# A change to a kernel

A Trainium2 kernel in Tile. Each change is traced through the code before it is run; then its result is given, and at the end why.

## The inputs

From the reference program:

~~~python
kernel_name = 'mk_conv_preact_d2_conv_nchw384_25aa02'
def setup_inputs(seed: int = 0):
    np.random.seed(seed)
    _w = jnp.asarray
    def _rec_inputs():
        import jax
        import jax.numpy as jnp
        _gk = jax.random.key(seed)
        x = -0.0001538 + 1 * jax.random.normal(jax.random.fold_in(_gk, 1), (4, 384, 64, 64), jnp.float32)
        return x
    x = _rec_inputs()
    def _L0_conv_setup():
        import jax, jax.numpy as jnp
        import numpy as np
        DIM = 384
        D_STATE = 16
        D_CONV = 4
        EXPAND = 2
        D_INNER = EXPAND * DIM
        DT_RANK = DIM // 16
        B_SZ, H_SP, W_SP = (4, 64, 64)
        def _silu(v):
            return v * jax.nn.sigmoid(v)
        key = jax.random.key(seed)
        ks = jax.random.split(key, 12)
        s = lambda k, shape, scale: jax.random.normal(k, shape, dtype=jnp.float32) * scale
        x = jax.random.normal(ks[0], (B_SZ, DIM, H_SP, W_SP), dtype=jnp.float32)
        inputs = {'x': x, 'ln_w': jnp.ones((DIM,), jnp.float32), 'ln_b': jnp.zeros((DIM,), jnp.float32), 'in_proj_w': s(ks[1], (2 * D_INNER, DIM), DIM ** (-0.5)), 'conv_w': s(ks[2], (D_INNER, 1, D_CONV), D_CONV ** (-0.5)), 'conv_b': s(ks[3], (D_INNER,), 0.02), 'x_proj_w': s(ks[4], (DT_RANK + 2 * D_STATE, D_INNER), D_INNER ** (-0.5)), 'dt_w': s(ks[5], (D_INNER, DT_RANK), DT_RANK ** (-0.5)), 'dt_b': s(ks[6], (D_INNER,), 0.5) - 4.0, 'A_log': jnp.log(jnp.broadcast_to(jnp.arange(1, D_STATE + 1, dtype=jnp.float32), (D_INNER, D_STATE))), 'D': jnp.ones((D_INNER,), jnp.float32), 'out_proj_w': s(ks[7], (DIM, D_INNER), D_INNER ** (-0.5))}
        return inputs
    _L0_conv_all = _L0_conv_setup()
    _L0_conv_in = {k: v for k, v in _L0_conv_all.items() if k in ('ln_w', 'ln_b', 'in_proj_w', 'conv_w', 'conv_b', 'x_proj_w', 'dt_w', 'dt_b', 'A_log', 'D', 'out_proj_w', )}
    del _L0_conv_all
    def _L1_conv_setup():
        import jax, jax.numpy as jnp
        import numpy as np
        K, P, S, HEADS = (3, 1, 2, 12)
        key = jax.random.key(seed)
        ks = jax.random.split(key, 6)
        B, C, H, W = (8, 384, 64, 64)
        k4h = K ** 4 * HEADS
        return {'x': jax.random.normal(ks[0], (B, C, H, W), jnp.float32), 'attn_w': jax.random.normal(ks[1], (k4h, C), jnp.float32) * 0.02, 'attn_b': jnp.zeros((k4h,), jnp.float32), 'conv_w': jax.random.normal(ks[2], (K * K * C, C), jnp.float32) * np.sqrt(2.0 / (K * K * C)), 'proj_w': jax.random.normal(ks[3], (C, C), jnp.float32) * 0.02, 'proj_b': jnp.zeros((C,), jnp.float32)}
    _L1_conv_all = _L1_conv_setup()
    _L1_conv_in = {k: v for k, v in _L1_conv_all.items() if k in ('attn_w', 'attn_b', 'conv_w', 'proj_w', 'proj_b', )}
    del _L1_conv_all
    return {
        "x": x,
        "L0_conv_ln_w": _L0_conv_in["ln_w"],
        "L0_conv_ln_b": _L0_conv_in["ln_b"],
        "L0_conv_in_proj_w": _L0_conv_in["in_proj_w"],
        "L0_conv_conv_w": _L0_conv_in["conv_w"],
        "L0_conv_conv_b": _L0_conv_in["conv_b"],
        "L0_conv_x_proj_w": _L0_conv_in["x_proj_w"],
        "L0_conv_dt_w": _L0_conv_in["dt_w"],
        "L0_conv_dt_b": _L0_conv_in["dt_b"],
        "L0_conv_A_log": _L0_conv_in["A_log"],
        "L0_conv_D": _L0_conv_in["D"],
        "L0_conv_out_proj_w": _L0_conv_in["out_proj_w"],
        "L1_conv_attn_w": _L1_conv_in["attn_w"],
        "L1_conv_attn_b": _L1_conv_in["attn_b"],
        "L1_conv_conv_w": _L1_conv_in["conv_w"],
        "L1_conv_proj_w": _L1_conv_in["proj_w"],
        "L1_conv_proj_b": _L1_conv_in["proj_b"],
    }
~~~

## The kernel

This version passes the check below. Parts that the changes do not touch are left out, as marked.

~~~python
from contextlib import ExitStack
import concourse.bass as bass
import concourse.tile as tile
from concourse import mybir
from concourse._compat import with_exitstack
F32 = mybir.dt.float32
AF = mybir.ActivationFunctionType
ALU = mybir.AluOpType
AX = mybir.AxisListType
P = 128
C = 384
NCB = C // P
DI = 768
NJ = DI // P
NS = 16
RK = 24
KC = 4
TM = 241
CG = 32
NQ = DI // CG
NG = NS // 4
HEADS = 12
HD = C // HEADS
KK = 9
GW = 11
EXP_LN = "natural_log_exp_and_others"
class InOrder:
    def __init__(self, tc, engine):
        self.tc = tc
        self.engine = engine
    def __getattr__(self, name):
        issue = getattr(self.engine, name)
        def call(*args, **kwargs):
            return self.tc.keep_in_program_order(issue(*args, **kwargs))
        return call
def group_norm_coeffs(pe, ve, ae, gp, small, psum, blk12, mhalf, st, sc, bi):
    mv = small.tile([P, NCB, 2], F32, tag="mv", name="mv")
    neg = small.tile([P, 1], F32, tag="mg", name="neg")
    dev = small.tile([P, NCB], F32, tag="dev", name="dev")
    for cb in range(NCB):
        ve.bn_aggr(mv[:, cb, :], st[cb])
    yield False
    ps = psum.tile([P, 2, TM], F32, tag="mm", name="pm")
    for cb in range(NCB):
        pe.matmul(ps[:, 0, 0:1], blk12, mv[:, cb, 0:1], start=(cb == 0), stop=(cb == NCB - 1))
    yield True
    ae.mul(neg, ps[:, 0, 0:1], -1.0)
    ae.activation(dev, mv[:, :, 0], AF.Square, bias=neg)
    yield False
    ps = psum.tile([P, 2, TM], F32, tag="mm", name="pv")
    for cb in range(NCB):
        pe.matmul(ps[:, 0, 0:1], blk12, mv[:, cb, 1:2], start=(cb == 0), stop=False)
    for cb in range(NCB):
        pe.matmul(ps[:, 0, 0:1], blk12, dev[:, cb : cb + 1], start=False, stop=(cb == NCB - 1))
    yield True
    ve.tensor_scalar_add(sc, ps[:, 0, 0:1], 1e-5)
    gp.tensor_tensor(sc, sc, mhalf[:, 0:1], ALU.pow)
    yield False
    ae.mul(bi, neg, sc)
@with_exitstack
def mamba_layer(ctx, tc, x, w, x1, sc1, bi1, consts, behind):
    nc = tc.nc
    B, _, L = x.shape
    blk12, ident, eps, one = consts
    pe, ve, ae, gp, sp = (
        InOrder(tc, e) for e in (nc.tensor, nc.vector, nc.scalar, nc.gpsimd, nc.sync)
    )
    wp = ctx.enter_context(tc.tile_pool(name="wp", bufs=1))
    small = ctx.enter_context(tc.tile_pool(name="small", bufs=2))
    io = ctx.enter_context(tc.tile_pool(name="io", bufs=2))
    fronts = ExitStack()
    wf = fronts.enter_context(tc.tile_pool(name="wf", bufs=1, side="right"))
    iof = fronts.enter_context(tc.tile_pool(name="iof", bufs=3, side="right"))
    front = fronts.enter_context(tc.tile_pool(name="front", bufs=1, side="right"))
    cross = ctx.enter_context(tc.tile_pool(name="cross", bufs=2))
    rep = ctx.enter_context(tc.tile_pool(name="rep", bufs=3))
    scan = ctx.enter_context(tc.tile_pool(name="scan", bufs=5))
    dram = ctx.enter_context(tc.tile_pool(name="dscr", bufs=3, space=bass.MemoryType.DRAM))
    pmm = ctx.enter_context(tc.tile_pool(name="pmm", bufs=2, space=bass.MemoryType.PSUM))
    pbb = ctx.enter_context(tc.tile_pool(name="pbb", bufs=1, space=bass.MemoryType.PSUM))
    pda = ctx.enter_context(tc.tile_pool(name="pda", bufs=1, space=bass.MemoryType.PSUM))
    py = ctx.enter_context(tc.tile_pool(name="py", bufs=1, space=bass.MemoryType.PSUM))
    def load(name, shape, pool=wp):
        t = pool.tile(shape, F32, tag=name, name=name)
        sp.dma_start(t, w[name])
        return t
    mhalf = wp.tile([P, 2], F32, tag="mhalf", name="mhalf")
    gp.memset(mhalf, -0.5)
    XT = 256
    XS = 512
    NX = L // XS
    coeffs = {}
    xstats = {}
    def x_load(b, i):
        n, cb = divmod(i, NCB)
        if i == 0:
            xstats[b] = small.tile([P, NCB, NX, 6], F32, tag="xst", name="xst", bufs=1)
        xs = iof.tile([P, NCB, XT], F32, tag="xt", name="xs").rearrange("p cb l -> p (cb l)")[:, :XS]
        sp.dma_start(xs, x[b, :, n * XS : (n + 1) * XS].rearrange("(p cb) l -> p cb l", cb=NCB)[:, cb])
        return xs
    def x_stat(b, i, xs):
        n, cb = divmod(i, NCB)
        ve.bn_stats(xstats[b][:, cb, n, :], xs)
    norms = []
    def x_coeffs(b):
        st = [xstats[b][:, cb].rearrange("p a s -> p (a s)") for cb in range(NCB)]
        sc = small.tile([P, 1], F32, tag="sc0", name="sc0")
        bi = small.tile([P, 1], F32, tag="bi0", name="bi0")
        avs = small.tile([P, P], F32, tag="avs", name="avs")
        bc = small.tile([P, 1], F32, tag="bc0", name="bc0")
        def parts():
            yield from group_norm_coeffs(pe, ve, ae, gp, small, pmm, blk12, mhalf, st, sc, bi)
            ae.mul(avs, avg, sc)
            yield False
            pb = pmm.tile([P, 2, TM], F32, tag="mm", name="pb")
            pe.matmul(pb[:, 0, 0:1], avg, bi, start=True, stop=True)
            yield True
            ve.scalar_tensor_tensor(bc, pb[:, 0, 0:1], -float(NCB), bi, ALU.mult, ALU.add)
        norms.append([parts(), False])
        coeffs[b] = (sc, avs, bc)
    def norm_part(reads):
        if norms and norms[0][1] == reads:
            norms[0][1] = next(norms[0][0], None)
            if norms[0][1] is None:
                norms.pop(0)
    avg = load("avg", [P, P], wf)
# ... lines 127 to 131 left out
    win = wf.tile([P, NCB, 2 * DI], F32, tag="win", name="win")
# ... lines 133 to 136 left out
    KX = 2 * NS + RK + 1
    xd = wf.tile([2 * CG, 1 + TM], F32, tag="xd", name="xd")
    gp.memset(xd, 1.0)
    wdt = wf.tile([KX, DI], F32, tag="wdt", name="wdt")
    sp.dma_start(wdt[2 * NS :, :], w["wdt"])
    alog = load("alog", [P, NQ, NG])
    sel = load("sel", [2 * NS, NG // 2, P], wf)
    cdiag = wf.tile([P, NJ, KC, P], F32, tag="cdiag", name="cdiag")
    ddiag = wp.tile([P, NJ, P], F32, tag="ddiag", name="ddiag")
    def w_taps(j0, j1):
        for j in range(j0, j1):
            for k in range(KC):
                gp.tensor_scalar(cdiag[:, j, k, :], ident, cw[:, j, k : k + 1], None, ALU.mult)
    pw = py.tile([P, TM], F32, tag="y", name="pw")
    bxz = wf.tile([P, 2 * NJ], F32, tag="bxz", name="bxz")
    cws = wf.tile([P, NJ], F32, tag="cws", name="cws")
    pad = wf.tile([P, NJ], F32, tag="pad", name="pad")
    def w_bias(j0, j1):
        for j in range(j0, j1):
            for cb in range(NCB):
                pe.matmul(
                    pw[:, j : j + 1],
                    win[:, cb, j * P : (j + 1) * P],
                    lnb[:, cb : cb + 1],
                    start=(cb == 0),
                    stop=(cb == NCB - 1),
                )
    def w_scale(half):
        js = slice(NJ * half, NJ * (half + 1))
        ve.tensor_copy(bxz[:, js], pw[:, js])
        for cb in range(NCB):
            part = win[:, cb, DI * half : DI * (half + 1)]
            ve.tensor_scalar(part, part, lnw[:, cb : cb + 1], None, ALU.mult)
    ae.preload_act_table_set(EXP_LN)
    aneg = wp.tile([P, NQ, NG], F32, tag="aneg", name="aneg")
    assert L == -(-L // TM) * TM - 1
    chunks = [(b, ci, t0, min(TM, L - t0)) for b in range(B) for ci, t0 in enumerate(range(0, L, TM))]
    NC = -(-L // TM)
    NU = NQ // 2
# ... lines 176 to 179 left out
    def f_load(c):
        c.xt = iof.tile([P, NCB, XT], F32, tag="xt", name="xt")
        sp.dma_start(
            c.xt[:, :, : c.n], x[c.b, :, c.t0 : c.t0 + c.n].rearrange("(p cb) l -> p cb l", cb=NCB)
        )
        if c.n < TM:
            gp.memset(c.xt[:, :, c.n : TM], 0.0)
    def f_mean(c):
        t = c.t
        c.sc, avs, c.bias = coeffs[c.b]
        c.ps = pmm.tile([P, 2, TM], F32, tag="mm", name="ps_ln")
        for cb in range(NCB):
            pe.matmul(c.ps[:, 0, :t], avs, c.xt[:, cb, :t], start=(cb == 0), stop=(cb == NCB - 1))
    def f_center(c, u=None):
        t = c.t
        c.u = front.tile([P, NCB, TM], F32, tag="u", name="u", bufs=2) if u is None else u
        ve.scalar_tensor_tensor(
            c.u[:, :, :t],
            c.xt[:, :, :t],
            c.sc,
            c.ps[:, 0:1, :t].to_broadcast([P, NCB, t]),
            ALU.mult,
            ALU.subtract,
        )
    def f_square(c):
        t, u = c.t, c.u
        c.sq = front.tile([P, NCB, TM], F32, tag="sq", name="sq")
        ae.activation(c.sq[:, :, :t], u[:, :, :t], AF.Square, bias=c.bias)
    def f_var(c):
        half = (c.t + 1) // 2
        c.spans = [(0, half), (c.t - half, half)]
        pv = pmm.tile([P, 2, TM], F32, tag="mm", name="ps_var")
        for i, (k0, n) in enumerate(c.spans):
            for cb in range(NCB):
                pe.matmul(
                    pv[:n, i, 0:1], c.sq[:, cb, k0 : k0 + n], onesc, start=(cb == 0), stop=(cb == NCB - 1)
                )
        c.pv = pv
    def f_root(c):
        n = c.spans[0][1]
        c.vs = front.tile([P, 2], F32, tag="vs", name="vs")
        ve.tensor_scalar_add(c.vs[:n, :], c.pv[:n, :, 0], 1e-5)
    def f_pow(c):
        n = c.spans[0][1]
        gp.tensor_tensor(c.vs[:n, :], c.vs[:n, :], mhalf[:n, :], ALU.pow)
    def f_rs(c):
        c.ps = pmm.tile([P, 2, TM], F32, tag="mm", name="ps_rs")
        for i, (k0, n) in enumerate(c.spans):
            pe.matmul(
                c.ps[:, 0, k0 : k0 + n],
                c.vs[:n, i : i + 1].to_broadcast([n, P]),
                ident[:n, :n],
                start=True,
                stop=True,
            )
    def f_scale(c):
        t, u = c.t, c.u
        ve.scalar_tensor_tensor(
            u[:, :, :t],
            u[:, :, :t],
            c.bias,
            c.ps[:, 0:1, :t].to_broadcast([P, NCB, t]),
            ALU.add,
            ALU.mult,
        )
    def project(c, jj):
        t = c.t
        pp = pmm.tile([P, 2, TM], F32, tag="mm", name="ps_in")
# ... lines 248 to 257 left out
    def f_x(c, jj):
        t = c.t
        if jj == 0:
            c.xb = front.tile([P, NJ, KC - 1 + TM], F32, tag="xb", name="xb")
# ... lines 262 to 267 left out
        if jj == NJ // 2 - 1 and c.t0 + c.n < L:
            halo[c.b] = small.tile([P, NJ, KC - 1], F32, tag="halo", name="halo")
            ae.copy(halo[c.b], c.xb[:, :, t : t + KC - 1])
    def f_conv(c, jj):
        t = c.t
        if jj == 0:
            c.xc = cross.tile([P, NJ, 1 + TM], F32, tag="xc", name="xc", bufs=3)
        pp = pmm.tile([P, 2, TM], F32, tag="mm", name="ps_cv")
# ... lines 276 to 281 left out
        for h in range(2):
            j = 2 * jj + h
            ae.activation(c.xc[:, j, 1:], pp[:, h, :t], AF.Identity, bias=cbias[:, j : j + 1])
    def f_z(c, jj):
        if jj == 0:
            c.zs = cross.tile([P, NJ, 1 + TM], F32, tag="zs", name="zs", bufs=3)
        pp = project(c, NJ // 2 + jj)
        for h in range(2):
            j = 2 * jj + h
            ae.activation(
                c.zs[:, j, 1:], pp[:, h, : c.t], AF.Identity, bias=bxz[:, NJ + j : NJ + j + 1]
            )
    def silu(c, name):
        g = getattr(c, name)
        ae.activation(g[:, :, 1:], g[:, :, 1:], AF.Silu)
        if c.ci == 0:
            gp.memset(g[:, :, 0:1], 0.0)
    def f_silu(c, *names):
        for name in names:
            silu(c, name)
        ae.preload_act_table_set(EXP_LN)
        if c.ci > 0:
            for name in names:
                ae.copy(getattr(c, name)[:, :, 0:1], getattr(c.last, name)[:, :, TM:])
    def f_bc(c):
        t = c.t
        px = pmm.tile([P, 2, TM], F32, tag="mm", name="ps_xd")
        for j in range(NJ):
            pe.matmul(
                px[: 2 * NS + RK, 0, :t], wx[:, j, :], c.xc[:, j, 1:], start=(j == 0), stop=(j == NJ - 1)
            )
        c.px = px
    def f_xd(c):
        t, px = c.t, c.px
        ae.copy(xd[: 2 * NS, 0:1], xd[: 2 * NS, TM:])
        ae.copy(xd[: 2 * NS + RK, 1:], px[: 2 * NS + RK, 0, :t])
        bcd = dram.tile([2, NG, 4, TM], F32, tag="bcd", name="bcd")
        for k in range(2):
            sp.dma_start(bcd[k].rearrange("g r t -> (g r) t"), xd[NS * k : NS * (k + 1), 1 - k : 1 - k + TM])
        c.bcd = bcd
    def f_dt(c, jj):
        t = c.t
        if jj == 0:
            c.dt = front.tile([P, NJ, TM], F32, tag="dt", name="dt")
        pp = pmm.tile([P, 2, TM], F32, tag="mm", name="ps_dt")
        for h in range(2):
            j = 2 * jj + h
            pe.matmul(
                pp[:, h, :t], wdt[2 * NS :, j * P : (j + 1) * P], xd[2 * NS : KX, 1:], start=True, stop=True
            )
        ae.activation(c.dt[:, 2 * jj : 2 * jj + 2, :t], pp[:, :, :t], AF.Exp)
    def f_store(v, name):
        d = dram.tile([NJ, CG, 4, TM], F32, tag=name, name=name)
        for q in range(4):
            sp.dma_start(d[:, :, q, :].rearrange("j c t -> c j t"), v[CG * q : CG * (q + 1)])
        return d
    def f_log(c):
        t = c.t
        ae.activation(c.dt[:, :, :t], c.dt[:, :, :t], AF.Ln, bias=one)
        c.dtd = f_store(c.dt, "dtd")
    def f_spread(c):
        t = c.t
        c.bc = []
        for k in range(2):
            m = cross.tile([P, 15 * k + NG * TM], F32, tag=f"bc{k}", name=f"bc{k}")[:, 15 * k :]
            m = m.rearrange("p (g t) -> p g t", g=NG)
            for r in range(4):
                sp.dma_start(
                    m[CG * r : CG * (r + 1)], c.bcd[k, :, r, :].unsqueeze(0).to_broadcast([CG, NG, TM])
                )
            c.bc.append(m)
    def f_b(c):
        for g in range(ND):
            pe.matmul(bp[:, g, : c.t], sel[:, g, :], xd[: 2 * NS, 1:], start=True, stop=True)
    def f_plog(c, jj):
        c.pl = pmm.tile([P, 2, TM], F32, tag="mm", name="ps_lg")
        ae.activation(c.pl, c.dt[:, 2 * jj : 2 * jj + 2, :], AF.Ln, bias=one)
    def f_dtx(c, jj):
        if jj == 0:
            c.dtx = front.tile([P, NJ, TM], F32, tag="dtx", name="dtx")
        ve.tensor_mul(c.dtx[:, 2 * jj : 2 * jj + 2, :], c.pl, c.xc[:, 2 * jj : 2 * jj + 2, 1:])
        if jj == NJ // 2 - 1:
            c.dxd = f_store(c.dtx, "dxd")
    EARLY, READY, SCAN, POOL, MID, LATE = range(6)
    def at(f, *args):
        def part(c):
            f(c, *args)
        part.f = f
        return part
    plan = {
# ... lines 372 to 388 left out
        (12, LATE): [at(f_conv, 2)],
        (13, POOL): [at(f_silu, "xc", "zs")],
        (14, POOL): [f_bc],
        (15, EARLY): [f_xd],
# ... lines 393 to 411 left out
    def chunk(k):
        if k not in live:
            c = live[k] = Chunk()
            c.b, c.ci, c.t0, c.n = chunks[k]
            c.t, c.last = TM, live.get(k - 1)
        return live[k]
    def catch_up(s, when):
        for r, w in sorted(plan):
            n = 6 * r + w
            if 0 <= n < 6 * 20 and ((n - 40) * 23 // 41 if n < 81 else 23 + (n - 81) * 22 // 36) == 6 * s + when:
                for part in plan[r, w]:
                    f = getattr(part, "f", None)
                    if f is f_silu:
                        silu(first, "zs")
                    if f is not f_x:
                        part(second)
    def parts(s, when):
        if s < 0:
            if s == -1 and when == POOL:
                for jj in range(NJ // 2):
                    f_x(second, jj)
            return
        for k in range(s // NU + 3, s // NU - 4, -1):
            if 0 <= k < len(chunks):
                r = s - NU * (k - 2)
                if k == 1 and r < 20:
                    catch_up(s, when)
                    continue
                for part in plan.get((r, when), []) + ends.get((r - 3 * NU, when), []):
                    part(chunk(k))
    das = [pda.tile([P, 1024], F32, tag=f"da{i}", name=f"da{i}") for i in range(2)]
    for da in das:
        ve.memset(da[:, : NG * (1 + TM)].rearrange("p (g s) -> p g s", g=NG)[:, :, 0:1], 0.0)
    bp = pbb.tile([P, 2, TM], F32, tag="bp", name="bp")
    ND = NG // 2
    units = {}
    states = {}
    class Unit:
        def __init__(self, n):
            k, m = divmod(n, NU)
            self.c = live[k]
            self.t = self.c.t
            self.seg = 1 + self.t
            self.j, h = divmod(m, 2)
            self.i0 = 2 * h
            self.q0 = 4 * self.j + self.i0
            self.first = h == 0
    def unit(n):
        if not 0 <= n < NU * len(chunks):
            return None
        if n not in units:
            units[n] = Unit(n)
        return units[n]
    def s_fetch(n):
        u, u2 = unit(n), unit(n + 1)
        c, t = u.c, u.t
        u.dtr = u2.dtr = rep.tile([P, 4, TM], F32, tag="dtr", name="dtr")
        dxr = rep.tile([P, 2, 496], F32, tag="dxr", name="dxr")[:, :, : 2 * TM]
        for m, d in ((dxr, c.dxd), (u.dtr.rearrange("p (a i) t -> p a (i t)", a=2), c.dtd)):
            for r in range(4):
                sp.dma_start(m[CG * r : CG * (r + 1)], d[u.j].rearrange("c (a i) t -> c a (i t)", a=2))
        dxr = dxr.rearrange("p a (i t) -> p a i t", i=2)
        u.dxr, u2.dxr = dxr[:, 0], dxr[:, 1]
    def s_inputs(u):
        c, t = u.c, u.t
        if c.t0 == 0 and u.q0 == 0:
            states[c.b] = small.tile([P, NQ, NG], F32, tag="st", name="st")
            ve.memset(states[c.b], 0.0)
        u.st = states[c.b]
        u.h = scan.tile([P, 2 * NG * (1 + TM)], F32, tag="h", name="h")
        u.h4 = u.h[:, : 2 * NG * u.seg].rearrange("p (k g s) -> p k g s", k=2, g=NG)
        gp.tensor_mul(
            u.h4[:, :, ND:, 1:],
            u.dxr[:, :, :t].unsqueeze(2).to_broadcast([P, 2, NG - ND, t]),
            c.bc[0][:, ND:, :t].unsqueeze(1).to_broadcast([P, 2, NG - ND, t]),
        )
    def s_inputs2(u):
        t = u.t
        ve.tensor_mul(
            u.h4[:, :, :ND, 1:],
            u.dxr[:, :, :t].unsqueeze(2).to_broadcast([P, 2, ND, t]),
            bp[:, :, :t].unsqueeze(1).to_broadcast([P, 2, ND, t]),
        )
    def s_decay(u, k):
        da, seg = das[k], u.seg
        for g in range(NG):
            ae.activation(
                da[:, g * seg + 1 : (g + 1) * seg],
                u.dtr[:, u.i0 + k, : u.t],
                AF.Exp,
                scale=aneg[:, u.q0 + k, g : g + 1],
            )
    def s_scan(u, k):
        hk = u.h[:, k * NG * u.seg : (k + 1) * NG * u.seg]
        ve.tensor_tensor_scan(hk, das[k][:, : NG * u.seg], hk, 0.0, ALU.mult, ALU.add)
    def s_carry(u):
        ae.copy(u.h4[:, :, :, 0:1], u.st[:, u.q0 : u.q0 + 2, :].unsqueeze(3))
    def s_save(u):
        ae.copy(u.st[:, u.q0 : u.q0 + 2, :].unsqueeze(3), u.h4[:, :, :, TM:])
    def s_outputs(u):
        gp.tensor_mul(
            u.h4[:, :, :, :TM], u.h4[:, :, :, :TM], u.c.bc[1].unsqueeze(1).to_broadcast([P, 2, NG, TM])
        )
    def s_sum(u, u2):
        c, t = u.c, u.t
        y = py.tile([P, TM], F32, tag="y", name="y")
        pe.matmul(y[:, :t], ddiag[:, u.j, :], c.xc[:, u.j, :TM], start=True, stop=False, skip_group_check=True)
        for g in range(NG):
            for i in range(4):
                h4 = (u, u2)[i // 2].h4
                pe.matmul(
                    y[CG * i : CG * (i + 1), :t],
                    ssum,
                    h4[:, i % 2, g, :TM],
                    start=False,
                    stop=(g == NG - 1),
                    skip_group_check=True,
                )
        u2.y = y
    def s_gate(u):
        c, t = u.c, u.t
        ve.tensor_mul(c.zs[:, u.j, :t], u.y[:, :t], c.zs[:, u.j, :t])
    st1 = {}
    def e_tokens(c, v):
        return v[c.b, :, c.t0 - 1 + c.lo : c.t0 - 1 + TM].rearrange("(p cb) l -> p cb l", cb=NCB)
    def e_load(c):
        c.lo = 1 if c.ci == 0 else 0
        c.xr = io.tile([P, NCB, XT], F32, tag="xr", name="xr")
        sp.dma_start(c.xr[:, :, c.lo : TM], e_tokens(c, x))
    def e_project(c, cb):
        lo = c.lo
        po = pmm.tile([P, 2, TM], F32, tag="mm", name="ps_out")
        pe.matmul(po[:, 0, lo:], ident, c.xr[:, cb, lo:TM], start=True, stop=False)
        for j in range(NJ):
            pe.matmul(po[:, 0, lo:], wout[:, j, cb, :], c.zs[:, j, lo:TM], start=False, stop=(j == NJ - 1))
        ae.copy(c.xr[:, cb, lo:TM], po[:, 0, lo:])
    def e_store(c):
        if c.ci == 0:
            st1[c.b] = small.tile([P, NCB, NC, 6], F32, tag="st1", name="st1")
        for cb in range(NCB):
            ve.bn_stats(st1[c.b][:, cb, c.ci, :], c.xr[:, cb, c.lo : TM])
        sp.dma_start(e_tokens(c, x1), c.xr[:, :, c.lo : TM])
        if c.ci == NC - 1:
            b = c.b
            st = [st1[b][:, cb].rearrange("p a s -> p (a s)") for cb in range(NCB)]
            made = group_norm_coeffs(
                pe, ve, ae, gp, small, pmm, blk12, mhalf, st, sc1[:, b : b + 1], bi1[:, b : b + 1]
            )
            norms.append([made, False])
    first, second, third = chunk(0), chunk(1), chunk(2)
    f_load(first)
    f_load(second)
    f_load(third)
    sp.dma_start(win[:, :, DI:], w["win"][:, :, DI:])
    ssum = load("ssum", [P, CG])
    dvec = load("dvec", [P, NJ])
# ... lines 568 to 603 left out
    f_center(third, io.tile([P, NCB, XT], F32, tag="xr", name="u"))
# ... lines 605 to 626 left out
    for j in range(NJ):
        gp.tensor_scalar(ddiag[:, j, :], ident, dvec[:, j : j + 1], None, ALU.mult)
    for jj in range(NJ // 2):
        f_z(first, jj)
    pending = []
    front_end = NU * (len(chunks) - 1) - 1
    for s in range(-4, NU * (len(chunks) + 2)):
        k, m = divmod(s, NU)
        if m % 2 == 0 and unit(s + 4) is not None:
            s_fetch(s + 4)
        parts(s, EARLY)
        if m % 4 == 3 or s >= NU * len(chunks):
            norm_part(False)
        if (u := unit(s + 1)) is not None:
            s_inputs2(u)
        if (u := unit(s - 3)) is not None and not u.first:
            s_gate(u)
        parts(s, READY)
        b, ci = chunks[k][:2] if 0 <= k < len(chunks) else (B, 0)
        if b + 1 < B:
            n, e = divmod(NU * ci + m - 3, NU // 2)
            if e == 0 and 0 < n <= NCB * NX:
                x_stat(b + 1, n - 1, pending.pop())
            if e == 1 and 0 <= n < NCB * NX:
                pending.append(x_load(b + 1, n))
            if e == 2 and n == NCB * NX:
                x_coeffs(b + 1)
        for i in range(2):
            if (u := unit(s)) is not None:
                s_scan(u, i)
            if i == 1:
                parts(s, SCAN)
            if (u := unit(s + 1)) is not None:
                if i == 0:
                    s_carry(u)
                s_decay(u, i)
            if i == 0 and (u := unit(s - 1)) is not None:
                s_save(u)
        if (u := unit(s - 1)) is not None:
            s_outputs(u)
        norm_part(True)
        parts(s, POOL)
        if (u := unit(s + 2)) is not None:
            s_inputs(u)
        if (u := unit(s - 2)) is not None and not u.first:
            s_sum(unit(s - 3), u)
        parts(s, MID)
        parts(s, LATE)
        if s == front_end:
            fronts.close()
        if s >= front_end:
            over = das[0] if s >= NU * len(chunks) - 1 else None
            behind(lambda: pmm.tile([P, 2, TM], F32, tag="mm", name="psv").rearrange("p a b -> p (a b)"), over)
NR = 4
ROWS = 2 * NR + 1
class OutlookTile:
    def __init__(self, i, H, W):
        self.NW = W // 2
        NT = H // (2 * NR)
        self.i, self.W = i, W
        self.b, self.t = divmod(i, NT)
        self.first, self.last = self.t == 0, self.t == NT - 1
        self.lo = 1 if self.first else 0
        self.vin, self.ain, self.bd = {}, {}, {}
    def load(self, sp, x1, xr):
        c, W = self, self.W
        for cb in range(NCB):
            sp.dma_start(
                xr[:, cb, c.lo :, :],
                x1[c.b, :, (2 * NR * c.t + c.lo - 1) * W : (2 * NR * c.t + ROWS - 1) * W].rearrange(
                    "(p cb) (r w) -> p cb r w", cb=NCB, w=W
                )[:, cb],
            )
        self.xr = xr
    def pixels(self, gp, ae, xp, sc1, bi1):
        c, W, b = self, self.W, self.b
        gp.memset(xp[:, 0, :, :, 0:1], 0.0)
        if c.first:
            gp.memset(xp[:, :, :, 0, :], 0.0)
        for kj in range(3):
            j0 = 1 if kj == 0 else 0
            w0 = 2 * j0 + kj - 1
            for odd in range(2):
                r0 = 1 if odd else 2 * c.lo
                i0 = NR + 1 if odd else c.lo
                i1 = ROWS if odd else NR + 1
                ae.activation(
                    xp[:, kj, :, i0:i1, j0:],
                    c.xr[:, :, r0:ROWS:2, w0 : W - 2 + kj : 2],
                    AF.Identity,
                    bias=bi1[:, b : b + 1],
                    scale=sc1[:, b : b + 1],
                )
            yield
        c.xf = xp.rearrange("p kj cb r w -> p kj cb (r w)")
    def pixel(self, q):
        ki, kj = divmod(q, 3)
        row = (0, NR + 1, 1)[ki]
        return self.xf[:, kj, :, row * self.NW : (row + NR) * self.NW]
    def pool(self, ve, t2, t3):
        self.t2 = t2
        ve.tensor_add(t2, self.pixel(4), self.pixel(5))
        ve.tensor_add(t3, self.pixel(7), self.pixel(8))
        ve.tensor_add(t2, t2, t3)
    def weights(self, pe, ve, ae, sp, psa, pool, wa, ab, ad):
        HO = HEADS * KK
        NH = HO * KK // 2
        for h in range(2):
            for cb in range(NCB):
# ... lines 736 to 741 left out
                )
        yield
        at = pool.tile([P, 2 * NH], F32, tag="at", name="at")
        ve.scalar_tensor_tensor(
# ... lines 746 to 753 left out
        mx = pool.tile([P, HO], F32, tag="mx", name="mx")
        ve.reduce_max(mx, at.rearrange("p (q a) -> p a q", q=KK), AX.X)
        ve.tensor_sub(qs, qs, mx.unsqueeze(1).to_broadcast([P, KK, HO]))
        yield
        ae.activation(at, at, AF.Exp, scale=float(HD) ** -0.5)
        rs = pool.tile([P, HO], F32, tag="rs", name="rs1")
# ... lines 760 to 762 left out
        sp.dma_start(ad[: P * KK, :].rearrange("(p q) a -> p (q a)", q=KK), at)
    def values(self, pe, wv, q, ps):
        pix = self.pixel(q)
        for cb in range(NCB):
            pe.matmul(ps, pix[:, cb, :], wv[:, cb, q, :], start=(cb == 0), stop=(cb == NCB - 1))
@with_exitstack
def outlook_layer(ctx, tc, x1, w, out, sc1, bi1, weights, ready):
    nc = tc.nc
    B, _, H, W = out.shape
    NW = W // 2
    NT = H // (2 * NR)
    HO = HEADS * KK
    NGW = 3
    VQ = 3
    pe, ve, ae, gp, sp = (
        InOrder(tc, e) for e in (nc.tensor, nc.vector, nc.scalar, nc.gpsimd, nc.sync)
    )
    wa, ab, wv, wpr, pb, own, vds, ads = (
        weights[name] for name in ("wa", "ab", "wv", "wpr", "pb", "own", "vds", "ads")
    )
    io = ctx.enter_context(tc.tile_pool(name="io1", bufs=3))
    act = ctx.enter_context(tc.tile_pool(name="act1", bufs=2))
    pa = ctx.enter_context(tc.tile_pool(name="pa", bufs=1, space=bass.MemoryType.PSUM))
    pv = ctx.enter_context(tc.tile_pool(name="pv", bufs=3, space=bass.MemoryType.PSUM))
    pt = ctx.enter_context(tc.tile_pool(name="pt", bufs=1, space=bass.MemoryType.PSUM))
    tiles = ready + [OutlookTile(i, H, W) for i in range(len(ready), B * NT)]
    def p_load(c):
        c.load(sp, x1, io.tile([P, NCB, ROWS, W], F32, tag="xr", name="xr"))
    def p_pixels(c):
        xp = act.tile([P, 3, NCB, ROWS, NW], F32, tag="xp", name="xp")
        for _ in c.pixels(gp, ae, xp, sc1, bi1):
            pass
        t2 = act.tile([P, NCB, NR * NW], F32, tag="t2", name="t2")
        t3 = act.tile([P, NCB, NR * NW], F32, tag="t3", name="t3", bufs=1)
        c.pool(ve, t2, t3)
    def p_weights(c):
        psa = pa.tile([P, 2, 512], F32, tag="psa", name="psa")
        c.made = c.weights(pe, ve, ae, sp, psa, act, wa, ab, ads[c.i % 2])
        next(c.made)
        next(c.made)
    def p_values(c, q):
        if q % VQ == 0:
            c.vst = act.tile([P, VQ, C], F32, tag="vst", name="vst", bufs=3)
        psv = pv.tile([P, 512], F32, tag="pv", name="psv")
        c.values(pe, wv, q, psv[:, :C])
        ae.copy(c.vst[:, q % VQ, :], psv[:, :C])
        if q % VQ == VQ - 1:
            sp.dma_start(
                vds[c.i % 2][: P * KK, :].rearrange("(p q) c -> p q c", q=KK)[:, q - VQ + 1 : q + 1, :], c.vst
            )
    def fetch(c, r, name, width, src):
        n = GW * KK
        dst = act.tile([n, NGW, width], F32, tag=name, name=name, bufs=3)
        for g in range(NGW):
            row = (r * NW + g * GW) * KK
            sp.dma_start(dst[:, g, :], src[row : row + n, :])
        return dst
    def p_fetch_weights(c, r):
        c.ain[r] = fetch(c, r, "ain", HO, ads[c.i % 2])
    def p_fetch_values(c, r):
        c.vin[r] = fetch(c, r, "vin", C, vds[c.i % 2])
    def p_blocks(c, r, part, parts):
        n = GW * KK
        if part == 0:
            c.bd[r] = act.tile([n, NGW, GW, HO], F32, tag="bd", name="bd")
# ... lines 828 to 831 left out
        elif part == 0:
            for g in range(NGW):
                gp.tensor_mul(
                    bd[:, g],
                    c.ain[r][:, g : g + 1, :].to_broadcast([n, GW, HO]),
                    own.unsqueeze(2).to_broadcast([n, GW, HO]),
                )
    def p_attend(c, r):
        c.ps = ps = pt.tile([P, NCB, 512], F32, tag="ps", name="ps")
        for g in range(NGW):
            nw = min(GW, NW - g * GW)
            n = nw * KK
            for hg in range(NCB):
                for i in range(4):
                    k = 4 * hg + i
                    pe.matmul(
                        ps[HD * i : HD * (i + 1), hg, g * GW * KK : g * GW * KK + n],
                        c.vin[r][:n, g, k * HD : (k + 1) * HD],
                        c.bd[r][:n, g, :nw, k * KK : (k + 1) * KK],
                        start=True,
                        stop=True,
                    )
    def p_fold(c, r):
        if r == 0:
            c.fold = fold = act.tile([P, NCB, ROWS, W + 2], F32, tag="fold", name="fold")
            if c.first:
                gp.memset(fold, 0.0)
            else:
                gp.memset(fold[:, :, 1:, :], 0.0)
                gp.tensor_copy(fold[:, :, 0, :], tiles[c.i - 1].fold[:, :, ROWS - 1, :])
        for hg in range(NCB):
            src = c.ps[:, hg, : NW * KK].rearrange("p (w ki kj) -> p ki w kj", ki=3, kj=3)
            dst = c.fold[:, hg, 2 * r : 2 * r + 3, 0:W].rearrange("p ki (w kj) -> p ki w kj", kj=2)
            ve.tensor_add(dst, dst, src[:, :, :, 0:2])
            dst = c.fold[:, hg, 2 * r : 2 * r + 3, 2 : W + 1 : 2]
            ve.tensor_add(dst, dst, src[:, :, :, 2])
    def p_project(c, r0, r1):
        if r0 == c.lo:
            c.ot = io.tile([P, NCB, ROWS, W], F32, tag="ot", name="ot", bufs=1)
# ... lines 871 to 873 left out
        for cb in range(NCB):
            for q0, q1 in spans:
                n = (q1 - q0) * W
                pso = pv.tile([P, 512], F32, tag="pv", name="pso")
# ... lines 878 to 885 left out
                ve.scalar_tensor_tensor(
                    c.ot[:, cb, q0:q1, :],
                    pso[:, :n].rearrange("p (r w) -> p r w", w=W),
                    pb[:, cb : cb + 1],
                    c.xr[:, cb, q0:q1, :],
                    ALU.add,
                    ALU.add,
# ... lines 893 to 898 left out
    def tile_at(i):
        return tiles[i] if 0 <= i < len(tiles) else None
    def ahead(old, mid, r):
        return (old, r) if r < NR else (mid, r - NR)
    for i in range(-1, len(tiles)):
        new, mid, old = tile_at(i + 2), tile_at(i + 1), tile_at(i)
        for r in range(NR):
            if old and r == 0:
                p_fetch_values(old, 0)
            if old and r + 1 < NR:
                p_fetch_values(old, r + 1)
            if mid and r == (1 if i == 0 else 0) and mid not in ready:
                p_weights(mid)
            c, k = ahead(old, mid, r + 2)
# ... lines 913 to 915 left out
            qs = ((0, 1, 2), (3, 4), (5, 6), (7, 8))[r]
            for n, q in enumerate(qs):
                if c:
                    p_blocks(c, k, n, len(qs))
                if mid and mid not in ready:
                    p_values(mid, q)
            if mid and r == (1 if i == 0 else 0) and mid not in ready:
                next(mid.made, None)
            if r == 0:
                if (done := tile_at(i - 1)) and done is not tiles[-1]:
                    p_project(done, done.lo, ROWS if done.last else 2 * NR)
                if new and new not in ready:
                    p_load(new)
            if old:
                p_attend(old, r)
                p_fold(old, r)
            if old is tiles[-1] and r > 0:
                p_project(old, (old.lo, 4, 6)[r - 1], (4, 6, ROWS)[r - 1])
            if i < 0 and r == 1:
                for c in ready:
                    p_load(c)
            if r == (0 if i < 0 else 2) and new and new not in ready:
                p_pixels(new)
def outlook_before(ctx, tc, w, x1, H, W, sc1, bi1, dram, weights, ready):
    nc = tc.nc
    pe, ve, ae, gp, sp = (
        InOrder(tc, e) for e in (nc.tensor, nc.vector, nc.scalar, nc.gpsimd, nc.sync)
    )
    NW = W // 2
    HO = HEADS * KK
    wp = ctx.enter_context(tc.tile_pool(name="wv1", bufs=1, side="right"))
    wv = weights["wv"] = wp.tile([P, NCB, KK, C], F32, tag="wv", name="wv")
    t2 = wp.tile([P, NCB, NR * NW], F32, tag="t2", name="t2")
    c = OutlookTile(0, H, W)
    ready.append(c)
    with tc.tile_pool(name="before", bufs=1, side="right") as early:
        c.load(sp, x1, early.tile([P, NCB, ROWS, W], F32, tag="xr", name="xr"))
        zero = early.tile([KK, C], F32, tag="zero", name="zero")
        gp.memset(zero, 0.0)
        vds = weights["vds"] = [dram.tile([P * KK + KK, C], F32, tag=f"vd{i}", name=f"vd{i}") for i in range(2)]
        ads = weights["ads"] = [dram.tile([P * KK + KK, HO], F32, tag=f"ad{i}", name=f"ad{i}") for i in range(2)]
# ... lines 957 to 959 left out
        made = c.pixels(gp, ae, early.tile([P, 3, NCB, ROWS, NW], F32, tag="xp", name="xp"), sc1, bi1)
        for q in range(KK):
            sp.dma_start(wv[:, :, q, :], w["wv"][:, :, q, :])
            if q % 2:
                psum, over = yield
                next(made, None)
        for q in range(KK):
            ps = psum()
            c.values(pe, wv, q, ps[:, :C])
            v = early.tile([P, C], F32, tag="v", name="v", bufs=4)
            ae.copy(v, ps[:, :C])
            sp.dma_start(vds[0][: P * KK, :].rearrange("(p q) c -> p q c", q=KK)[:, q, :], v)
            if q % 2:
                psum, over = yield
        c.pool(ve, t2, early.tile([P, NCB, NR * NW], F32, tag="t3", name="t3"))
        yield
    wp = ctx.enter_context(tc.tile_pool(name="wp1", bufs=1, side="right"))
    na = HO * KK
# ... lines 978 to 984 left out
    for name, shape in shapes.items():
        weights[name] = wp.tile(shape, F32, tag=name, name=name)
    for cb in range(NCB):
        sp.dma_start(weights["wa"][:, cb], w["wa"][:, cb])
    for name in ("ab", "wpr", "pb", "own"):
        sp.dma_start(weights[name], w[name])
    while True:
        psum, over = yield
        if over is not None:
            break
    parts = c.weights(
# ... lines 996 to 998 left out
    for _ in range(4):
        yield
    next(parts)
    next(parts, None)
@with_exitstack
def layers(ctx, tc, w, out):
    nc = tc.nc
    x = w["x"]
    B, _, H, W = x.shape
    dram = ctx.enter_context(tc.tile_pool(name="dram", bufs=1, space=bass.MemoryType.DRAM))
    cp = ctx.enter_context(tc.tile_pool(name="cp", bufs=1))
    x1 = dram.tile([B, C, H * W], F32, tag="x1", name="x1")
    blk12 = cp.tile([P, P], F32, tag="blk12", name="blk12")
    nc.sync.dma_start(blk12, w["blk12"])
    ident = cp.tile([P, P], F32, tag="ident", name="ident")
    nc.sync.dma_start(ident, w["ident"])
    eps = cp.tile([P, 1], F32, tag="eps", name="eps")
    nc.gpsimd.memset(eps, 1e-5)
    one = cp.tile([P, 1], F32, tag="one", name="one")
    nc.gpsimd.memset(one, 1.0)
    sc1 = cp.tile([P, B], F32, tag="sc1", name="sc1")
    bi1 = cp.tile([P, B], F32, tag="bi1", name="bi1")
    consts = (blk12, ident, eps, one)
    weights, ready = {}, []
    later = outlook_before(ctx, tc, w, x1, H, W, sc1, bi1, dram, weights, ready)
    def behind(*room):
        try:
            later.send(room if started else None)
        except StopIteration:
            pass
        started.append(True)
    started = []
    mamba_layer(tc, x.rearrange("b c h w -> b c (h w)"), w, x1, sc1, bi1, consts, behind)
    outlook_layer(tc, x1, w, out, sc1, bi1, weights, ready)
def layouts(inputs):
    import numpy as np
    g = {k: np.asarray(v) for k, v in inputs.items()}
    c = np.ascontiguousarray
    def inner(v):
        v = v.reshape(NJ, P, *v.shape[1:])
        return c(np.swapaxes(v, 0, 1))
    a = {}
    a["x"] = c(g["x"])
# ... lines 1042 to 1046 left out
    wx = g["L0_conv_x_proj_w"]
    a["wx"] = inner(np.concatenate([wx[RK:], wx[:RK]], 0).T)
    a["wdt"] = c(np.concatenate([g["L0_conv_dt_w"].T, g["L0_conv_dt_b"][None]], 0))
    a["alog"] = c(
        g["L0_conv_A_log"].reshape(NQ, CG, NG, 4).transpose(3, 1, 0, 2).reshape(P, NQ, NG)
# ... lines 1052 to 1056 left out
    ab = g["L1_conv_attn_b"].reshape(HEADS * KK, KK).T.reshape(1, -1)
    a["ab"] = c(np.repeat(ab, P, 0))
    a["wv"] = c(g["L1_conv_conv_w"].reshape(KK, C, C).transpose(2, 0, 1).reshape(P, NCB, KK, C))
    wpr = g["L1_conv_proj_w"].T.reshape(NCB, P, P, NCB)
    a["wpr"] = c(wpr.transpose(1, 0, 3, 2))
    a["pb"] = c(g["L1_conv_proj_b"].reshape(P, NCB))
    f = np.float32
    a["ident"] = np.eye(P, dtype=f)
    a["avg"] = np.full((P, P), 1.0 / C, f)
    a["blk12"] = np.kron(np.eye(P // 4, dtype=f), np.full((4, 4), 1.0 / 12.0, f)).astype(f)
    a["onesc"] = np.full((P, 1), 1.0 / C, f)
    r = np.arange(P)
    k = np.arange(2 * NS)
    a["sel"] = c(
        np.stack([(k[:, None] == 4 * i + r[None, :] // CG).astype(f) for i in range(NG // 2)], 1)
    )
    a["own"] = np.repeat(np.eye(GW, dtype=f), KK, 0)
    a["ssum"] = (r[:, None] % CG == np.arange(CG)[None, :]).astype(f)
    return a
def kernel(**inputs):
    import concourse.bacc as bacc
    from concourse.bass_utils import run_bass_kernel_spmd
    arrays = {f"in_{k}": v for k, v in layouts(inputs).items()}
    nc = bacc.Bacc("TRN2", target_bir_lowering=False, num_devices=1)
    w = {
        k[3:]: nc.dram_tensor(k, v.shape, F32, kind="ExternalInput").ap() for k, v in arrays.items()
    }
    out = nc.dram_tensor("out", arrays["in_x"].shape, F32, kind="ExternalOutput").ap()
# ... lines 1085 to 1089 left out
~~~

## The check

Each version is built for the chip and then run in the instruction-level simulator with its race detector on. The run must end, and the outputs must be finite and agree with the reference within bounds. A version can fail by a data race, a semaphore race, a deadlock, NaN or inf, wrong values, a read of memory that it has not written, or a refusal by the build. The simulator fills memory that was never written with NaN and refuses most reads of bytes that still belong to an earlier tile. Tile gives a tile its slot at its first write; tiles of one tag take their slots in the order in which the code first writes them, while other ready work may be reordered; a deadlock over slots is found when the kernel is built. The race detector takes semaphore waits and drains, with what follows from them, as order. Queue order serves between TensorE's matmuls and transposes, except in the row-tile case below; on another engine it does not order a compute instruction's write after an earlier compute instruction's read, whatever the distance. It also counts as data races, when nothing orders them, two engines on one PSUM bank and 32-partition quadrant, reads included; two matmuls from different row tiles of one tiling mode into one bank and quadrant; and two Pool instructions in which different Q7 cores both read or both write the same 16 partitions, the cores being counted from each operand's start partition. A wait on an engine's compute instruction covers its earlier compute instructions. Most reads of SBUF or PSUM bytes last written under another tensor's name are refused, padding included.

## Change 1, to the kernel above

~~~diff
--- before.py
+++ after.py
@@ -514,7 +514,9 @@
         )
     def s_sum(u, u2):
         c, t = u.c, u.t
-        y = py.tile([P, TM], F32, tag="y", name="y")
+        if u.j % 2 == 0:
+            c.y = py.tile([P, 2, TM], F32, tag="y", name="y")
+        y = c.y[:, u.j % 2]
         pe.matmul(y[:, :t], ddiag[:, u.j, :], c.xc[:, u.j, :TM], start=True, stop=False, skip_group_check=True)
         for g in range(NG):
             for i in range(4):
@@ -527,10 +529,10 @@
                     stop=(g == NG - 1),
                     skip_group_check=True,
                 )
-        u2.y = y
     def s_gate(u):
         c, t = u.c, u.t
-        ve.tensor_mul(c.zs[:, u.j, :t], u.y[:, :t], c.zs[:, u.j, :t])
+        zs = c.zs[:, u.j - 1 : u.j + 1, :t]
+        ve.tensor_mul(zs, c.y[:, :, :t], zs)
     st1 = {}
     def e_tokens(c, v):
         return v[c.b, :, c.t0 - 1 + c.lo : c.t0 - 1 + TM].rearrange("(p cb) l -> p cb l", cb=NCB)
@@ -548,8 +550,8 @@
     def e_store(c):
         if c.ci == 0:
             st1[c.b] = small.tile([P, NCB, NC, 6], F32, tag="st1", name="st1")
-        for cb in range(NCB):
-            ve.bn_stats(st1[c.b][:, cb, c.ci, :], c.xr[:, cb, c.lo : TM])
+        for i, cbs in enumerate((slice(0, 2), slice(2, NCB))):
+            ve.bn_stats(st1[c.b][:, i, c.ci, :], c.xr[:, cbs, c.lo : TM])
         sp.dma_start(e_tokens(c, x1), c.xr[:, :, c.lo : TM])
         if c.ci == NC - 1:
             b = c.b
@@ -639,7 +641,7 @@
             norm_part(False)
         if (u := unit(s + 1)) is not None:
             s_inputs2(u)
-        if (u := unit(s - 3)) is not None and not u.first:
+        if (u := unit(s - 3)) is not None and not u.first and u.j % 2:
             s_gate(u)
         parts(s, READY)
         b, ci = chunks[k][:2] if 0 <= k < len(chunks) else (B, 0)
~~~

### Trace

1. The diff, hunk by hunk.
   - `s_sum`: the PSUM tile of pool `py`, tag `"y"`, grows from `[P, TM]` to `[P, 2, TM]`. It is made only for even `u.j` and kept as `c.y`. `y` becomes `c.y[:, u.j % 2]`.
   - End of `s_sum` and `s_gate`: `u2.y = y` is gone. The gate multiplies both halves of `c.y` into `c.zs[:, u.j - 1 : u.j + 1, :t]`.
   - `e_store`: three `bn_stats`, one per `cb`, become two. One covers `xr` blocks 0 and 1, the other covers block 2. They write `st1[..][:, 0, ci]` and `st1[..][:, 1, ci]`.
   - Main loop: the gate is issued only when `u.j % 2` is 1.

2. Size of the new `y`. Two halves of 241 fp32 take 2 × 241 × 4 = 1928 bytes, which is under the 2048 of one bank. `pw` shares the tag with `[P, TM]`, 964 bytes. PSUM tiles are padded to one bank, so `py` with `bufs=1` still holds one bank. Each matmul writes 241 columns or fewer inside it. No space question arises.

3. Loop trips for the pair. Unit n has `m = n % 12`, `j, h = divmod(m, 2)`. The sum runs at step s when unit s-2 has h = 1.
   - First trips: units 0 and 1 give j = 0, with `s_sum` at s = 3, where `c.y` is made and half 0 is written. Units 2 and 3 give j = 1, with `s_sum` at s = 5 writing half 1. The gate for unit 3 comes at s = 6, with `u.j - 1 : u.j + 1` = 0:2.
   - Middle: j = 2 at s = 7 makes a new `c.y`, one step after the gate of s = 6. j = 3 is summed at s = 9 and gated at s = 10 over 2:4.
   - Last of the chunk: j = 4 at s = 11, j = 5 at s = 13, gate at s = 14 over 4:6. The next chunk's j = 0 sum is at s = 15.
   The single slot is always read by its gate before the next tile's first write in program order. Six is even, so no pair straddles a chunk. No cycle over the slot appears.

4. Does the second `start=True` spoil the first half? The ddiag matmul for odd j uses `start=True` on the same bank and all four quadrants. The Trainium skill's PSUM page says that this clears the written bits over the whole bank but leaves the data. Half 0 is complete by then: its last `g == NG - 1` matmuls were issued two steps earlier on the same in-order queue, and nothing accumulates into it again. In half 1, ddiag sets the bits of columns 241 to 481 on all 128 partitions, and the ssum matmuls with `start=False` add. Sound values result.

5. Could PE and VectorE meet on the bank? The only reader of `c.y` is the gate, which names both halves and follows both sums. Tile's RAW dependency makes it wait for the last matmul. The next `c.y` waits for that gate through the slot release. The ssum matmuls all use 128 input rows and differ only in output columns, so there are no different row tiles. Closed by `if ... not u.first and u.j % 2: s_gate(u)`.

6. The gate's operands. `zs` is `[P, 2, 241]` in SBUF with row pitch 242, and `c.y[:, :, :t]` is `[P, 2, 241]` in PSUM. There is one PSUM input, fp32 everywhere, and equal shapes. Output and the SBUF input are the same elements, so there is no partial overlap. The gate of even j is now two steps later, but never later than the old gate of odd j. `e_project` reads every j in each call, so it already had to follow j = 5. Column 241 (`TM:`), which the next chunk's `ae.copy` takes from `c.last`, lies outside `:t`. Closed.

7. The `bn_stats` inputs. The slices are `slice(0, 2)` and `slice(2, 3)`. With `c.lo` = 0 the first covers 2 × 241 = 482 values per partition, with `c.lo` = 1 it covers 480. Both are below the 512 that `x_stat` passes at once. The second covers 241 or 240. The input is now three-dimensional with pitch 256; whether `bn_stats` folds both free dimensions into one set of six numbers is something the Trainium skill does not say. The source bytes are all written: `e_project` copies `c.xr[:, cb, c.lo : TM]` for each of the three cb.

8. The `bn_stats` outputs. `st1[c.b]` is `[P, NCB, NC, 6]` = `[P, 3, 17, 6]`. `enumerate` gives i = 0 and i = 1 only.
   - ci = 0: writes `[:, 0, 0, :]` and `[:, 1, 0, :]`.
   - ci = 8: writes `[:, 0, 8, :]` and `[:, 1, 8, :]`.
   - ci = 16: writes `[:, 0, 16, :]` and `[:, 1, 16, :]`.
   Does anything else write `[:, 2]`? The only statements that touch `st1` are in `e_store`, and there is no memset of it. The 17 × 6 = 102 floats, 408 bytes per partition, at index 2 are never written.

9. Who reads index 2? At `c.ci == NC - 1`, `st = [st1[b][:, cb].rearrange("p a s -> p (a s)") for cb in range(NCB)]` is unchanged, so it holds three entries. `group_norm_coeffs` runs `for cb in range(NCB): ve.bn_aggr(mv[:, cb, :], st[cb])`, and cb = 2 reads all 102 unwritten floats. Its first `next` is made by `norm_part(False)`, so the read is reached for image 0 soon after chunk 16's store.

10. Could those bytes hold something usable? `small` is opened on the left side after `wp` and stays open for the whole layer; only `dram` and `cp` stand before the layer's pools. Tag `"st1"` has two slots, and image 0 takes one at its first write. No earlier tile had that slot, so the bytes are unwritten NaN fill. The result would go through `mv[:, 2]`, the `blk12` matmuls, `sc1`, `bi1` and then every output pixel of the second layer.

11. A second fault behind it: even with index 2 absent, the `blk12` weights of 1/12 average three equal blocks, while index 0 now stands for two blocks and index 1 for one. The mean would be weighted wrongly. That is met later than the unwritten read.

12. Weighing. The PSUM pairing and the merged gate hold in every trip. The fault certain on every schedule is the `bn_aggr` of `st1[b][:, 2]`, which nothing writes. The open point of step 7 is unknown builder behaviour and carries no verdict. NaN on the way is the consequence of the same read, so the cause named first is the read of never-written memory. The forecast is a failure through that read, with NaN as the closest alternative label.

Verdict before the run: it reads memory that it has not written, or goes out of bounds (chance of passing: 2 in 100).

### Result

The version read memory that it had not written, or went out of bounds.

~~~text
RuntimeError: Attempt to read data for sbuf tensor st1_1900 (id: 185) accessed memory that's uninitialized
~~~

## Trying a fix

Steps 8 and 9 found this fault: `st1_1900` in the message is the `st1` tile, whose index 2 no `bn_stats` writes while `bn_aggr` reads it. The repair tried here reads only indices 0 and 1, and also restores the block weights of step 11.

~~~diff
--- before.py
+++ after.py
@@ -550,5 +550,5 @@
     def e_store(c):
         if c.ci == 0:
-            st1[c.b] = small.tile([P, NCB, NC, 6], F32, tag="st1", name="st1")
+            st1[c.b] = small.tile([P, 2, NC, 6], F32, tag="st1", name="st1")
         for i, cbs in enumerate((slice(0, 2), slice(2, NCB))):
             ve.bn_stats(st1[c.b][:, i, c.ci, :], c.xr[:, cbs, c.lo : TM])
@@ -556,5 +556,5 @@
         if c.ci == NC - 1:
             b = c.b
-            st = [st1[b][:, cb].rearrange("p a s -> p (a s)") for cb in range(NCB)]
+            st = [st1[b][:, i].rearrange("p a s -> p (a s)") for i in (0, 0, 1)]
             made = group_norm_coeffs(
                 pe, ve, ae, gp, small, pmm, blk12, mhalf, st, sc1[:, b : b + 1], bi1[:, b : b + 1]
~~~

Every index of the smaller tile is written in all 17 chunks. Using index 0 twice gives its pooled mean and variance the weight of two blocks, so the 1/12 sums still give the group's mean and total variance. The list keeps three entries of 102 floats. The remaining risk is whether `bn_stats` folds its two free dimensions into one set of six numbers, or that the merged gate hides a fault. Both look less likely than a pass. Chance of passing: 85 in 100.

The patched version passed the check.

The run confirms that the unwritten read is gone and that the outputs agree with the reference; the patched version was not run on a chip. The patch cures the fault and keeps the whole change. It gives up nothing but leaves a second `bn_aggr` over index 0, where `group_norm_coeffs` could aggregate that index once. No run tested the `(0, 0, 1)` weighting or the paired gate alone.

## Why change 1 failed

The deciding rule, that no byte is read before it is written, is the check's. Before the change, `for cb in range(NCB)` in `e_store` and the list over `range(NCB)` that feeds `bn_aggr` covered the same three indices, so all that was read had been written.

A chip would be harmed too (not run): `bn_aggr` would fold leftover SBUF bytes into `sc1` and `bi1`. The `1.0 / 12.0` weights would also be wrong for this split if each index were passed once.

The trace in hindsight. The forecast of the trace was right, and by the real cause. Steps 8 and 9 decided it, and both hold.

Step 7 left open whether `bn_stats` folds two free dimensions into six numbers. The patched version keeps that call and agrees with the reference, which bears the folding out for the simulator. It also leaves the paired PSUM tile and the merged gate of steps 2 to 6 as they were, and passes with them. Step 11's weighting is met in the patched version by passing index 0 twice, with `blk12` unchanged. Step 8's statement that only `e_store` touches `st1` holds for the printed lines; parts of `mamba_layer` are left out, and the message confirms that the bytes read were unwritten.

To carry over. When a change regroups a loop that fills a tile, compare the indices now written with every reader's range. Where the tile holds statistics, also recheck any averaging constant that assumed the old number of equal groups.
